# A change to a kernel

A Trainium2 kernel in Tile for eight cores. Each change is traced through the code before it is run; then its result is given, and at the end why.

## The inputs

From the reference program:

~~~python
kernel_name = 'mk_prb_d1_jaxref_r8_6d6c79'
~~~

The reference program's inputs, by name, type and shape, before any split over the cores:

~~~text
L0_attn_x: bfloat16 [4, 1024, 128]
L0_attn_in_proj_w: bfloat16 [256, 128]
L0_attn_in_proj_b: bfloat16 [256]
L0_attn_conv_w: bfloat16 [128, 1, 4]
L0_attn_conv_b: bfloat16 [128]
L0_attn_x_proj_w: bfloat16 [96, 128]
L0_attn_x_proj_b: bfloat16 [96]
L0_attn_dt_proj_w: bfloat16 [128, 64]
L0_attn_dt_proj_b: bfloat16 [128]
L0_attn_A_log: bfloat16 [1, 16]
L0_attn_D_param: bfloat16 [128]
L0_attn_out_proj_w: bfloat16 [128, 128]
L0_attn_out_proj_b: bfloat16 [128]
L0_attn_skip_proj_w: bfloat16 [128, 128]
L0_attn_skip_proj_b: bfloat16 [128]
L0_ffn_rms_w: bfloat16 [128]
L0_ffn_gate_w: bfloat16 [8, 128]
L0_ffn_W1: bfloat16 [8, 128, 512]
L0_ffn_b1: bfloat16 [8, 512]
L0_ffn_W2: bfloat16 [8, 512, 128]
L0_ffn_b2: bfloat16 [8, 128]
~~~

## The kernel

This version passes the check below.

~~~python
import numpy as np
import ml_dtypes
import concourse.bass as bass
from concourse import mybir
from concourse.libnrt import CoreAddress, logical_to_physical_core_id, get_dma_mask_from_physical
F32 = mybir.dt.float32
BF = mybir.dt.bfloat16
U32 = mybir.dt.uint32
I32 = mybir.dt.int32
AF = mybir.ActivationFunctionType
ALU = mybir.AluOpType
AX = mybir.AxisListType
ENG = mybir.EngineType
def input_shard_spec():
    return {
        "L0_attn_x": (("core_a", "core_b"), None, None),
        "L0_attn_A_log": (None, "hbm"),
    }
def kernel(tc, ins, outs):
    nc = tc.nc
    V, S, G, T, Y = nc.vector, nc.scalar, nc.gpsimd, nc.tensor, nc.sync
    out = outs[0]
    x = ins["L0_attn_x"]
    NS = 8
    PAD = 3
    NB = 15
    KS = (slice(0, 4), slice(4, 6), slice(6, 8))
    TS = ((0, 512), (512, 256), (768, 256))
    idn = np.eye(128, dtype=np.float32)
    def table(name, a):
        return nc.inline_tensor(np.ascontiguousarray(a).astype(ml_dtypes.bfloat16), name=name)
    sel = np.zeros((128, 2, 16), np.float32)
    for jj in range(2):
        for n in range(8):
            sel[64 + 8 * jj + n, jj, n] = 1.0
            sel[80 + 8 * jj + n, jj, 8 + n] = 1.0
    cmn = np.zeros((128, 4), np.float32)
    for t in range(3):
        for k in range(3 - t):
            cmn[k, t] = 1.0
    half01 = np.zeros((128, 128), np.float32)
    half01[0:2, :] = 0.5
    rep = lambda v: np.tile(np.asarray(v, np.float32)[None, :], (128, 1))
    tabA = table("tabA", np.concatenate([idn, sel.reshape(128, 32), cmn], axis=1))
    tabB = table("tabB", np.concatenate([np.triu(np.ones((128, 128)), 1), np.ones((128, 128)), rep(8 - np.arange(8)), rep(64 * np.arange(8)), rep(np.arange(16)), 0.5 * idn, half01, idn, 0 * idn, idn], axis=1))
    with (
        tc.sbuf_pool(name="cst", bufs=1) as cst,
        tc.sbuf_pool(name="big", bufs=1) as big,
        tc.sbuf_pool(name="wk", bufs=2) as wk,
        tc.psum_pool(name="pm", bufs=3) as pm,
        tc.psum_pool(name="ph", bufs=2) as ph,
        tc.psum_pool(name="pacc", bufs=1) as pacc,
        tc.manual_schedule(),
    ):
        xa = big.tile([128, 8, 128], BF, name="xa")
        w_in = cst.tile([128, 2, 128], BF, name="w_in")
        tA = cst.tile([128, 164], BF, name="tA")
        cw = cst.tile([128, 4], BF, name="cw")
        vec = cst.tile([128, 6], BF, name="vec")
        wx = cst.tile([96, 129], BF, name="wx")
        w_dt = cst.tile([128, 64], BF, name="w_dt")
        alog = cst.tile([128, NS], BF, name="alog")
        gw = cst.tile([8, 128], BF, name="gw")
        rmsb = cst.tile([8, 128], BF, name="rmsb")
        tB = cst.tile([128, 928], BF, name="tB")
        w_os = cst.tile([128, 2, 128], BF, name="w_os")
        brow = cst.tile([128, 128], BF, name="brow")
        b1p = cst.tile([128, 512], BF, name="b1p")
        b2p = cst.tile([128, 128], BF, name="b2p")
        W1 = big.tile([128, 8, 512], BF, name="W1")
        W2 = big.tile([128, 8, 512], BF, name="W2")
        col = lambda a: a.rearrange("(p o) -> p o", o=1)
        row = lambda a: a.rearrange("(o p) -> o p", o=1)
        Y.dma_start(out=xa[:, 0:4, :], in_=x[0, 0:512, :].rearrange("(p k) d -> p k d", k=4))
        S.dma_start(out=w_in[:], in_=ins["L0_attn_in_proj_w"].rearrange("(a p) d -> p a d", p=128))
        S.dma_start(out=cw[:], in_=ins["L0_attn_conv_w"].rearrange("d a k -> d (a k)"))
        Y.dma_start(out=xa[:, 4:6, :], in_=x[0, 512:768, :].rearrange("(p k) d -> p k d", k=2))
        S.dma_start(out=tA[:], in_=tabA[:, :])
        Y.dma_start(out=xa[:, 6:8, :], in_=x[0, 768:1024, :].rearrange("(p k) d -> p k d", k=2))
        Y.dma_start(out=vec[:, 0:2], in_=ins["L0_attn_in_proj_b"].rearrange("(a p) -> p a", p=128))
        Y.dma_start(out=vec[:, 2:3], in_=col(ins["L0_attn_conv_b"]))
        Y.dma_start(out=wx[:, 0:128], in_=ins["L0_attn_x_proj_w"][:, :])
        Y.dma_start(out=wx[:, 128:129], in_=col(ins["L0_attn_x_proj_b"]))
        Y.dma_start(out=w_dt[:], in_=ins["L0_attn_dt_proj_w"][:, :])
        Y.dma_start(out=vec[:, 3:4], in_=col(ins["L0_attn_dt_proj_b"]))
        Y.dma_start(out=gw[:], in_=ins["L0_ffn_gate_w"][:, :])
        Y.dma_start(out=rmsb[:], in_=ins["L0_ffn_rms_w"][:].partition_broadcast(8))
        Y.dma_start(out=tB[:], in_=tabB[:, :])
        Y.dma_start(out=alog[:], in_=ins["L0_attn_A_log"].rearrange("a n -> (a n)").partition_broadcast(128))
        Y.dma_start(out=vec[:, 4:5], in_=col(ins["L0_attn_D_param"]))
        Y.dma_start(out=vec[:, 5:6], in_=col(ins["L0_ffn_rms_w"]))
        ident = tA[:, 0:128]
        selt = tA[0:96, 128:160].rearrange("p (j n) -> p j n", j=2)
        cm = tA[0:3, 160:163]
        ustr, onesm, rv, m64, i16 = tB[:, 0:128], tB[:, 128:256], tB[:, 256:264], tB[:, 264:272], tB[:, 272:288]
        ihalf, h01 = tB[:, 288:416], tB[:, 416:544]
        t3 = tB[:, 544:928].rearrange("p (a m) -> p a m", a=3)
        S.preload_act_table_set("silu_and_others")
        wz = cst.tile([128, 512], BF, name="wz")
        V.memset(wz[:], 0.0)
        jt = T.partition_id() % 2
        jv = V.partition_id() % 2
        jg = G.partition_id() % 2
        pwarm = pm.tile([128, 512], F32, name="pwarm", tag="m")
        for _ in range(8):
            T.matmul(out=pwarm[:], lhsT=wz[:, 0:128], rhs=wz[:], start=True, stop=True)
        xnT = big.tile([128, PAD + 1024], BF, name="xnT")
        G.memset(xnT[:, 0:PAD], 0.0)
        G.memset(brow[:], 0.0)
        G.memset(b1p[:], 0.0)
        G.memset(b2p[:], 0.0)
        io = cst.tile([128, 64 * NB], F32, name="io")
        G.iota(io[:], pattern=[[1, 64 * NB]], base=0, channel_multiplier=0, allow_small_or_imprecise_dtypes=True)
        pidx = cst.tile([128, 1], F32, name="pidx")
        G.iota(pidx[:], pattern=[[0, 1]], base=0, channel_multiplier=1, allow_small_or_imprecise_dtypes=True)
        mv = cst.tile([128, 8, 2], F32, name="mv")
        rs = cst.tile([128, 8], F32, name="rs")
        nmr = cst.tile([128, 8], F32, name="nmr")
        mhalf = cst.tile([128, 8], F32, name="mhalf")
        G.memset(mhalf[:], -0.5)
        xn = big.tile([128, 8, 128], BF, name="xn")
        cwf = cst.tile([128, 4], F32, name="cwf")
        vecf = cst.tile([128, 6], F32, name="vecf")
        def stats(h):
            st = wk.tile([128, 4, 6], F32, name=f"st{h}", tag="st")
            for q in range(4):
                V.bn_stats(out=st[:, q, :], in_=xa[:, 4 * h + q, :])
            for q in range(4):
                V.bn_aggr(out=mv[:, 4 * h + q, :], in_=st[:, q, :])
            sl = slice(4 * h, 4 * h + 4)
            V.tensor_scalar(out=rs[:, sl], in0=mv[:, sl, 1], scalar1=1e-5, scalar2=None, op0=ALU.add)
            G.tensor_tensor(out=rs[:, sl], in0=rs[:, sl], in1=mhalf[:, 0:4], op=ALU.pow)
        def normalize(h, acts):
            sl = slice(4 * h, 4 * h + 4)
            V.scalar_tensor_tensor(out=nmr[:, sl], in0=mv[:, sl, 0], scalar=-1.0, in1=rs[:, sl], op0=ALU.mult, op1=ALU.mult)
            pt = pm.tile([128, 4, 128], BF, name=f"pt{h}", tag="m")
            for q in range(4):
                i = 4 * h + q
                if q in acts:
                    S.activation(out=xn[:, i, :], in_=xa[:, i, :], func=AF.Identity, scale=rs[:, i:i + 1], bias=nmr[:, i:i + 1])
                else:
                    V.tensor_scalar(out=xn[:, i, :], in0=xa[:, i, :], scalar1=mv[:, i, 0:1], scalar2=rs[:, i:i + 1], op0=ALU.subtract, op1=ALU.mult)
            for q in range(4):
                T.transpose(out=pt[:, q, :], in_=xn[:, 4 * h + q, :], identity=ident)
            return pt
        wk4 = cst.tile([128, 4, 128], BF, name="wk4")
        wT = cst.tile([128, 5, 128], BF, name="wT")
        V.tensor_copy(out=cwf[:], in_=cw[:])
        for k in range(4):
            S.activation(out=wk4[:, k, :], in_=w_in[:, 0, :], func=AF.Copy, scale=cwf[:, k:k + 1])
        pw = pm.tile([128, 6, 128], BF, name="pw", tag="m")
        for k in range(4):
            T.transpose(out=pw[:, k, :], in_=wk4[:, k, :], identity=ident)
        T.transpose(out=pw[:, 4, :], in_=w_in[:, 1, :], identity=ident)
        stats(0)
        stats(1)
        V.tensor_copy(out=vecf[:, 0:3], in_=vec[:, 0:3])
        nbw = cst.tile([128, 3], BF, name="nbw")
        V.tensor_scalar(out=nbw[:], in0=cwf[:, 0:3], scalar1=vecf[:, 0:1], scalar2=-1.0, op0=ALU.mult, op1=ALU.mult)
        pt0 = normalize(0, (3,))
        cs = cst.tile([128, 1], F32, name="cs")
        V.reduce_sum(out=cs[:], in_=cwf[:], axis=AX.X)
        T.transpose(out=pw[0:3, 5, :], in_=nbw[:, :], identity=ident)
        S.copy(out=wT[:], in_=pw[:, 0:5, :])
        bconv = cst.tile([128, 1], F32, name="bconv")
        V.scalar_tensor_tensor(out=bconv[:], in0=cs[:], scalar=vecf[:, 0:1], in1=vecf[:, 2:3], op0=ALU.mult, op1=ALU.add)
        xo = xnT[:, PAD:PAD + 512].rearrange("d (p k) -> d k p", k=4)
        V.tensor_copy(out=xo[:, 0:2, :], in_=pt0[:, 0:2, :])
        S.copy(out=xo[:, 2:4, :], in_=pt0[:, 2:4, :])
        nbT = cst.tile([3, 128], BF, name="nbT")
        V.tensor_copy(out=nbT[:], in_=pw[0:3, 5, :])
        xc = big.tile([128, 1024], BF, name="xc")
        sres = big.tile([128, 1024], BF, name="sres")
        dl = big.tile([128, 1024], F32, name="dl")
        u = big.tile([128, 1024], BF, name="u")
        def conv(h):
            b = PAD + 512 * h
            z = pm.tile([128, 512], F32, name=f"z{h}", tag="m")
            for k in range(4):
                T.matmul(out=z[:], lhsT=wT[:, k, :], rhs=xnT[:, b - 3 + k:b + 509 + k], start=(k == 0), stop=(k == 3 and h == 1))
            if h == 0:
                T.matmul(out=z[:, 0:3], lhsT=nbT[:], rhs=cm, start=False, stop=True)
            S.activation(out=xc[:, 512 * h:512 * h + 512], in_=z[:], func=AF.Silu, bias=bconv[:, 0:1])
        def resid(h):
            b = PAD + 512 * h
            prs = pm.tile([128, 512], F32, name=f"prs{h}", tag="m")
            T.matmul(out=prs[:], lhsT=wT[:, 4, :], rhs=xnT[:, b:b + 512], start=True, stop=True)
            S.activation(out=sres[:, 512 * h:512 * h + 512], in_=prs[:], func=AF.Silu, bias=vecf[:, 1:2])
        pq = ph.tile([128, 512], F32, name="pq", tag="hp")
        pqb = ph.tile([128, 1024], BF, name="pqb", tag="hp")
        wbT = cst.tile([128, 16], BF, name="wbT")
        bbc = cst.tile([16, 1], F32, name="bbc")
        wdT = cst.tile([64, 128], BF, name="wdT")
        wcT = cst.tile([128, 128], BF, name="wcT")
        bdt = cst.tile([128, 1], F32, name="bdt")
        sj = selt[:, bass.ds(jt, 1), :].rearrange("p o n -> p (o n)")
        T.transpose(out=pqb[0:64, 0:128], in_=w_dt[:, :], identity=ident)
        T.matmul(out=pq[:, 0:16], lhsT=wx[:, 0:128], rhs=sj, start=True, stop=True)
        T.matmul(out=pq[0:16, 16:17], lhsT=sj, rhs=wx[:, 128:129], start=True, stop=True)
        V.tensor_copy(out=wdT[:], in_=pqb[0:64, 0:128])
        V.tensor_copy(out=wbT[:], in_=pq[:, 0:16])
        V.tensor_copy(out=bbc[:], in_=pq[0:16, 16:17])
        pt1 = normalize(1, (3,))
        conv(0)
        T.matmul(out=pq[:, 32:160], lhsT=wx[0:64, 0:128], rhs=wdT[:], start=True, stop=True)
        T.matmul(out=pq[:, 160:161], lhsT=wdT[:], rhs=wx[0:64, 128:129], start=True, stop=True)
        for c in (1, 2):
            t0, L = TS[c]
            V.tensor_copy(out=xnT[:, PAD + t0:PAD + t0 + L].rearrange("d (p k) -> d k p", k=2), in_=pt1[:, 2 * c - 2:2 * c, :])
        gf = cst.tile([8, 128], F32, name="gf")
        gm = cst.tile([8, 1], F32, name="gm")
        ghl = cst.tile([8, 2, 128], BF, name="ghl")
        V.tensor_tensor(out=gf[:], in0=gw[:], in1=rmsb[:], op=ALU.mult)
        V.tensor_copy(out=vecf[:, 3:6], in_=vec[:, 3:6])
        V.reduce_sum(out=gm[:], in_=gf[:], axis=AX.X)
        V.tensor_copy(out=wcT[:], in_=pq[:, 32:160])
        V.tensor_scalar(out=gm[:], in0=gm[:], scalar1=1.0 / 128, scalar2=None, op0=ALU.mult)
        V.tensor_tensor(out=bdt[:], in0=pq[:, 160:161], in1=vecf[:, 3:4], op=ALU.add)
        V.tensor_scalar(out=gf[:], in0=gf[:], scalar1=gm[:, 0:1], scalar2=None, op0=ALU.subtract)
        bcd = nc.dram_tensor("bcd", [2, 16, 512], BF)
        bcs = big.tile([128, 16, 1024], BF, name="bcs")
        bcv = [cst.tile([16, 512], BF, name=f"bcv{h}") for h in range(2)]
        def rows(h):
            pb = pm.tile([16, 512], F32, name=f"pb{h}", tag="m")
            T.matmul(out=pb[:], lhsT=wbT[:], rhs=xc[:, 512 * h:512 * h + 512], start=True, stop=True)
            V.tensor_scalar(out=bcv[h][:], in0=pb[:], scalar1=bbc[:, 0:1], scalar2=None, op0=ALU.add)
            Y.dma_start(out=bcd[h, :, :], in_=bcv[h][:])
            for n0 in (0, 8, 4, 12):
                Y.dma_start(out=bcs[:, n0:n0 + 4, 512 * h:512 * h + 512], in_=bcd[h, n0:n0 + 4, :].partition_broadcast(128))
        ptx = pm.tile([128, 5, 128], BF, name="ptx", tag="m")
        for k in range(4):
            T.transpose(out=ptx[:, k, :], in_=xa[:, bass.ds(4 * jt + k, 1), :].rearrange("p o d -> p (o d)"), identity=ident)
        V.tensor_copy(out=ghl[:, 0, :], in_=gf[:])
        V.tensor_tensor(out=ghl[:, 1, :], in0=gf[:], in1=ghl[:, 0, :], op=ALU.subtract)
        resid(0)
        conv(1)
        for h in range(2):
            Y.dma_start(out=W1[:, 4 * h:4 * h + 4, :], in_=ins["L0_ffn_W1"][4 * h:4 * h + 4, :, :].rearrange("e d f -> d e f"))
        for i in range(2):
            T.transpose(out=ptx[:, 4, 8 * i:8 * i + 8], in_=ghl[:, i, :], identity=ident[0:8, 0:8])
        rows(0)
        xrT = big.tile([128, 4, 128], BF, name="xrT")
        V.tensor_copy(out=xrT[:], in_=ptx[:, 0:4, :])
        gT = cst.tile([128, 16], BF, name="gT")
        V.tensor_copy(out=gT[:], in_=ptx[:, 4, 0:16])
        resid(1)
        rows(1)
        def softplus(h):
            pdt = pm.tile([128, 512], F32, name=f"pdt{h}", tag="m")
            T.matmul(out=pdt[:], lhsT=wcT[:], rhs=xc[:, 512 * h:512 * h + 512], start=True, stop=True)
            S.activation(out=dl[:, 512 * h:512 * h + 512], in_=pdt[:], func=AF.Softplus, bias=bdt[:, 0:1])
        softplus(0)
        softplus(1)
        for h in range(2):
            Y.dma_start(out=W2[:, 4 * h:4 * h + 4, :], in_=ins["L0_ffn_W2"][4 * h:4 * h + 4, :, :].rearrange("e (p a) d -> p e (a d)", a=4))
        Y.dma_start(out=b1p[0:8, :], in_=ins["L0_ffn_b1"][:, :])
        Y.dma_start(out=b2p[0:8, :], in_=ins["L0_ffn_b2"][:, :])
        Y.dma_start(out=w_os[:, 0, :], in_=ins["L0_attn_out_proj_w"][:, :])
        Y.dma_start(out=w_os[:, 1, :], in_=ins["L0_attn_skip_proj_w"][:, :])
        Y.dma_start(out=brow[0:1, :], in_=row(ins["L0_attn_out_proj_b"]))
        Y.dma_start(out=brow[1:2, :], in_=row(ins["L0_attn_skip_proj_b"]))
        aneg = cst.tile([128, NS], F32, name="aneg")
        S.activation(out=aneg[:], in_=alog[:], func=AF.Exp)
        G.tensor_scalar(out=aneg[:], in0=aneg[:], scalar1=-1.0, scalar2=None, op0=ALU.mult)
        a = big.tile([128, NS, 1024], F32, name="a")
        def decay(n, h):
            sl = slice(512 * h, 512 * h + 512)
            S.activation(out=a[:, n, sl], in_=dl[:, sl], func=AF.Exp, scale=aneg[:, n:n + 1])
        ms = cst.tile([128, 8], F32, name="ms")
        G.tensor_tensor(out=ms[:], in0=rs[:], in1=rs[:], op=ALU.mult)
        G.tensor_tensor(out=ms[:], in0=ms[:], in1=mv[:, :, 1], op=ALU.mult)
        r2 = cst.tile([128, 8], F32, name="r2")
        G.tensor_scalar(out=r2[:], in0=ms[:], scalar1=1e-6, scalar2=None, op0=ALU.add)
        G.tensor_tensor(out=r2[:], in0=r2[:], in1=mhalf[:], op=ALU.pow)
        own = bass.ds(4 * jg, 4)
        rf = cst.tile([128, 4], F32, name="rf")
        G.tensor_tensor(out=rf[:], in0=rs[:, own], in1=r2[:, own], op=ALU.mult)
        xnr = big.tile([128, 4, 128], BF, name="xnr")
        G.tensor_tensor(out=xnr[:], in0=xn[:, own, :], in1=r2[:, own].unsqueeze(2).broadcast_to([128, 4, 128]), op=ALU.mult)
        pg = pm.tile([128, 4, 8], F32, name="pg", tag="m")
        for k in range(4):
            for i in range(2):
                T.matmul(out=pg[:, k, :], lhsT=xrT[:, k, :], rhs=gT[:, 8 * i:8 * i + 8], start=(i == 0), stop=(i == 1))
        lg = cst.tile([128, 4, 8], F32, name="lg")
        V.tensor_copy(out=lg[:], in_=pg[:])
        mx = cst.tile([128, 4], F32, name="mx")
        V.reduce_max(out=mx[:], in_=lg[:], axis=AX.X)
        b8 = lambda t: t[:].unsqueeze(2).broadcast_to([128, 4, 8])
        oh = cst.tile([128, 4, 8], F32, name="oh")
        rvb = rv.unsqueeze(1).broadcast_to([128, 4, 8])
        V.tensor_tensor(out=oh[:], in0=lg[:], in1=b8(mx), op=ALU.is_equal)
        V.tensor_tensor(out=lg[:], in0=lg[:], in1=b8(mx), op=ALU.subtract)
        V.tensor_tensor(out=oh[:], in0=oh[:], in1=rvb, op=ALU.mult)
        G.tensor_tensor(out=lg[:], in0=lg[:], in1=b8(rf), op=ALU.mult)
        m2 = cst.tile([128, 4], F32, name="m2")
        V.reduce_max(out=m2[:], in_=oh[:], axis=AX.X)
        ohb = cst.tile([128, 4, 8], BF, name="ohb")
        V.tensor_tensor(out=ohb[:], in0=rvb, in1=b8(m2), op=ALU.is_equal)
        pr = pm.tile([128, 5, 8], F32, name="pr", tag="m")
        T.matmul(out=pr[:], lhsT=wz[:, 0:128], rhs=wz[:, 0:40], start=True, stop=False)
        T.matmul(out=pr[:, 0:4, :], lhsT=ustr, rhs=ohb[:], start=False, stop=False)
        for g in range(4):
            T.matmul(out=pr[:, g + 1:5, :], lhsT=onesm, rhs=ohb[:, g:g + 1, :].broadcast_to([128, 4 - g, 8]), start=False, stop=(g == 3))
        V.tensor_tensor(out=u[:, 0:512], in0=dl[:, 0:512], in1=xc[:, 0:512], op=ALU.mult)
        nbm = cst.tile([128, 8, 8], F32, name="nbm")
        V.tensor_tensor(out=nbm[:], in0=pr[:, 4, :].unsqueeze(2).broadcast_to([128, 8, 8]), in1=m64.unsqueeze(1).broadcast_to([128, 8, 8]), op=ALU.is_gt)
        nb = cst.tile([128, 8], F32, name="nb")
        V.reduce_sum(out=nb[:], in_=nbm[:], axis=AX.X)
        ci = cst.tile([128, 8], F32, name="ci")
        V.tensor_tensor_scan(out=ci[:], data0=onesm[:, 0:8], data1=nb[:], initial=0.0, op0=ALU.mult, op1=ALU.add)
        bex = cst.tile([128, 8], F32, name="bex")
        V.tensor_tensor(out=bex[:], in0=ci[:], in1=nb[:], op=ALU.subtract)
        cmp = cst.tile([128, 16, 8], F32, name="cmp")
        V.tensor_tensor(out=cmp[:], in0=i16.unsqueeze(2).broadcast_to([128, 16, 8]), in1=ci[:].unsqueeze(1).broadcast_to([128, 16, 8]), op=ALU.is_ge)
        ps = cst.tile([128, 4, 8], F32, name="ps")
        V.scalar_tensor_tensor(out=ps[:], in0=bex[:].unsqueeze(1).broadcast_to([128, 4, 8]), scalar=64.0, in1=pr[:, 0:4, :], op0=ALU.mult, op1=ALU.add)
        eb = cst.tile([128, 16], F32, name="eb")
        V.reduce_sum(out=eb[:], in_=cmp[:], axis=AX.X)
        V.tensor_tensor(out=ps[:], in0=ps[:], in1=ohb[:], op=ALU.mult)
        ebi = cst.tile([128, 16], I32, name="ebi")
        V.tensor_scalar(out=ebi[:], in0=eb[:], scalar1=7.0, scalar2=None, op0=ALU.min)
        pos = cst.tile([128, 4], F32, name="pos")
        V.reduce_sum(out=pos[:], in_=ps[:], axis=AX.X)
        ohs = cst.tile([128, 16], BF, name="ohs")
        V.tensor_scalar(out=ohs[:], in0=eb[:], scalar1=7.0, scalar2=pidx[:, 0:1], op0=ALU.min, op1=ALU.is_equal)
        posi = cst.tile([128, 4], I32, name="posi")
        G.tensor_copy(out=posi[:], in_=pos[:])
        P = big.tile([128, 4, 64 * NB], BF, name="P")
        for g in range(4):
            V.tensor_scalar(out=P[:, g, :], in0=io[:], scalar1=pos[:, g:g + 1], scalar2=None, op0=ALU.is_equal)
        V.tensor_tensor(out=u[:, 512:1024], in0=dl[:, 512:1024], in1=xc[:, 512:1024], op=ALU.mult)
        for n in range(4):
            decay(n, 0)
        S.activation(out=lg[:], in_=lg[:], func=AF.Exp)
        HB = ((0, 8), (8, 7))
        xg = big.tile([128, 64 * NB], BF, name="xg")
        for b0, nbk in HB:
            sl = slice(64 * b0, 64 * (b0 + nbk))
            pxg = ph.tile([128, 64 * nbk], F32, name=f"pxg{b0}", tag="hp")
            for g in range(4):
                T.matmul(out=pxg[:], lhsT=xnr[:, g, :], rhs=P[:, g, sl], start=(g == 0), stop=(g == 3))
            S.activation(out=xg[:, sl], in_=pxg[:], func=AF.Copy, scale=vecf[:, 5:6])
        for n in range(4, 8):
            decay(n, 0)
        for n in range(8):
            decay(n, 1)
        _, ev = nc.values_load_multi_w_load_instructions(ebi[0:1, 0:NB], engines=[ENG.PE], min_val=0, max_val=7, skip_runtime_bounds_check_because="clamped to 7 by the min above")
        W1v = W1[:].rearrange("d e (p a) -> d e a p", a=4)
        b1v = b1p[:].rearrange("e (p a) -> e a p", a=4)
        hsb = big.tile([128, 4, 64 * NB], BF, name="hsb")
        ysb = big.tile([64, 16, 128], BF, name="ysb")
        y2d = nc.dram_tensor("y2d", [64 * NB, 128], BF)
        def up(hf, q):
            b0, nbk = HB[hf]
            hp = ph.tile([128, 64 * nbk], F32, name="hp", tag="hp")
            T.matmul(out=hp[:], lhsT=b1v[:, q, :], rhs=ohs[:, b0:b0 + nbk].unsqueeze(2).broadcast_to([128, nbk, 64]), start=True, stop=False)
            for b in range(nbk):
                T.matmul(out=hp[:, 64 * b:64 * b + 64], lhsT=W1v[:, bass.ds(ev[b0 + b], 1), q, :].rearrange("d o p -> d (o p)"), rhs=xg[:, 64 * (b0 + b):64 * (b0 + b + 1)], start=False, stop=(b == nbk - 1))
            S.activation(out=hsb[:, q, 64 * b0:64 * (b0 + nbk)], in_=hp[:], func=AF.Silu)
        y2s = {}
        def down(b):
            i, k = b // 4, b % 4
            if k == 0:
                y2s[i] = pacc.tile([64, 4, 128], F32, name=f"y2{i}", tag=f"y2{i % 2}")
            o = y2s[i][:, k, :]
            T.matmul(out=o, lhsT=ohs[:, b:b + 1].broadcast_to([128, 64]), rhs=b2p[:], start=True, stop=False)
            for q in range(4):
                T.matmul(out=o, lhsT=hsb[:, q, 64 * b:64 * b + 64], rhs=W2[:, bass.ds(ev[b], 1), 128 * q:128 * q + 128].rearrange("f o d -> f (o d)"), start=False, stop=(q == 3))
            if k == 3 or b == NB - 1:
                S.copy(out=ysb[:, 4 * i:4 * i + k + 1, :], in_=y2s[i][:, 0:k + 1, :])
                Y.dma_start(out=y2d[256 * i:256 * i + 64 * (k + 1), :].rearrange("(g p) d -> p g d", p=64), in_=ysb[:, 4 * i:4 * i + k + 1, :])
        ffn_units = [lambda q=q: up(0, q) for q in range(4)]
        for q in range(4):
            ffn_units += [lambda q=q: up(1, q), lambda q=q: down(2 * q), lambda q=q: down(2 * q + 1)]
        ffn_units += [lambda b=b: down(b) for b in range(8, NB)]
        dbu = big.tile([128, NS, 1024], BF, name="dbu")
        hst = big.tile([128, NS, 1024], BF, name="hst")
        diagD = cst.tile([128, 128], BF, name="diagD")
        got = big.tile([128, 8, 1024], BF, name="got")
        send = big.tile([128, 8, 128], BF, name="send")
        groups = [(0, 0, 2), (0, 2, 4), (0, 4, 6), (0, 6, 8), (1, 0, 4), (1, 4, 8), (2, 0, 4), (2, 4, 6), (2, 6, 8)]
        def pre(c, n0, n1, e):
            t0, L = TS[c]
            sl = slice(t0, t0 + L)
            ub = u[:, sl].unsqueeze(1).broadcast_to([128, n1 - n0, L])
            e.tensor_tensor(out=dbu[:, n0:n1, sl], in0=bcs[:, n0:n1, sl], in1=ub, op=ALU.mult)
        def scan(c, n0, n1, yp):
            t0, L = TS[c]
            for n in range(n0, n1):
                init = 0.0 if c == 0 else hst[:, n, t0 - 1:t0]
                V.tensor_tensor_scan(out=hst[:, n, t0:t0 + L], data0=a[:, n, t0:t0 + L], data1=dbu[:, n, t0:t0 + L], initial=init, op0=ALU.mult, op1=ALU.add)
            yc = wk.tile([128, n1 - n0, L], BF, name="yc", tag="yc", bufs=3)
            V.tensor_tensor(out=yc[:], in0=hst[:, n0:n1, t0:t0 + L], in1=bcs[:, 8 + n0:8 + n1, t0:t0 + L], op=ALU.mult)
            for n in range(n0, n1):
                T.matmul(out=yp[:], lhsT=ident, rhs=yc[:, n - n0, :], start=False, stop=(n == NS - 1))
        def y0(c):
            t0, L = TS[c]
            yp = pacc.tile([128, L], F32, name=f"yp{c}", tag="yp")
            T.matmul(out=yp[:], lhsT=diagD[:], rhs=xc[:, t0:t0 + L], start=True, stop=False)
            return yp
        def gated(c, yp):
            t0, L = TS[c]
            yg = cst.tile([128, L], BF, name=f"yg{c}")
            V.tensor_tensor(out=yg[:], in0=yp[:], in1=sres[:, t0:t0 + L], op=ALU.mult)
            return yg
        G.tensor_scalar(out=diagD[:], in0=ihalf, scalar1=vecf[:, 4:5], scalar2=None, op0=ALU.mult)
        pw2 = pm.tile([128, 2, 128], BF, name="pw2", tag="m")
        wT2 = cst.tile([128, 2, 128], BF, name="wT2")
        pool_pre = {(0, 4), (0, 6), (1, 0), (1, 4), (2, 0)}
        pre(*groups[0], V)
        pre(*groups[1], V)
        G.memset(got[:, :, 0:512].bitcast(U32), 0)
        for g in groups:
            if g[0:2] in pool_pre:
                pre(*g, G)
        G.memset(got[:, :, 512:1024].bitcast(U32), 0)
        yps, ygs = {}, {}
        for s, (c, n0, n1) in enumerate(groups):
            if s + 2 < len(groups) and groups[s + 2][0:2] not in pool_pre:
                pre(*groups[s + 2], V)
            if n0 == 0:
                if c:
                    ygs[c - 1] = gated(c - 1, yps[c - 1])
                yps[c] = y0(c)
            scan(c, n0, n1, yps[c])
            if s == 1:
                for i in range(2):
                    T.transpose(out=pw2[:, i, :], in_=w_os[:, i, :], identity=ident)
                V.tensor_copy(out=wT2[:, 0, :], in_=pw2[:, 0, :])
                V.tensor_scalar(out=wT2[:, 1, :], in0=pw2[:, 1, :], scalar1=0.5, scalar2=None, op0=ALU.mult)
            if s >= 2:
                for _ in range(3):
                    if ffn_units:
                        ffn_units.pop(0)()
        for f in ffn_units:
            f()
        sm = cst.tile([128, 4], F32, name="sm")
        V.reduce_sum(out=sm[:], in_=lg[:], axis=AX.X)
        V.reciprocal(out=sm[:], in_=sm[:])
        ffg = big.tile([128, 4, 128], BF, name="ffg")
        ffm = big.tile([128, 4, 128], BF, name="ffm")
        for g in range(4):
            G.indirect_dma_start(out=ffg[:, g, :], out_offset=None, in_=y2d[:, :], in_offset=bass.IndirectOffsetOnAxis(ap=posi[:, g:g + 1], axis=0))
        G.tensor_tensor(out=ffm[:], in0=ffg[:], in1=sm[:].unsqueeze(2).broadcast_to([128, 4, 128]), op=ALU.mult)
        ygs[2] = gated(2, yps[2])
        for c in range(3):
            t0, L = TS[c]
            sl = KS[c]
            K = sl.stop - sl.start
            xk = xnT[:, PAD + t0:PAD + t0 + L].rearrange("d (p k) -> d k p", k=K)
            yk = ygs[c][:].rearrange("d (p k) -> d k p", k=K)
            po = pm.tile([128, K, 128], F32, name="po", tag="m")
            T.matmul(out=po[:], lhsT=ihalf, rhs=xa[:, sl, :], start=True, stop=False)
            T.matmul(out=po[:], lhsT=h01, rhs=brow[:].unsqueeze(1).broadcast_to([128, K, 128]), start=False, stop=False)
            mc = t3[:, bass.ds(jt + (1 if c else 0), 1), :].rearrange("p o m -> p (o m)")
            for k in range(K):
                T.matmul(out=po[:, k, :], lhsT=xk[:, k, :], rhs=wT2[:, 1, :], start=False, stop=False)
            for k in range(K):
                T.matmul(out=po[:, k, :], lhsT=yk[:, k, :], rhs=wT2[:, 0, :], start=False, stop=False)
            g0 = sl.start % 4
            T.matmul(out=po[:], lhsT=mc, rhs=ffm[:, g0:g0 + K, :], start=False, stop=True)
            V.tensor_copy(out=send[:, sl, :], in_=po[:])
        with tc.collective(replica_groups=[list(range(8))], shared_outs=[got[:]], sems=3) as cc:
            for c in range(3):
                gs = slice(128 * KS[c].start, 128 * KS[c].stop)
                for arm in tc.SwitchCoreId([ENG.Pool], n=128):
                    r = arm.logical % 8
                    if r != 0:
                        tgt = logical_to_physical_core_id(arm.logical - r, 0)
                        ca = CoreAddress.from_physical(tgt)
                        mask = get_dma_mask_from_physical(arm.pa.phys, tgt)
                        cc.remote_dma(got[:, r, gs], send[:, KS[c], :].rearrange("p k d -> p (k d)"), remote_sem=cc.sems[c], pid=ca.pnc, routing_id=ca.rid, dma_engine_mask=mask)
                    else:
                        cc.wait_entry_barrier(synchronizes=[got[:, :, gs]])
                        cc.wait_inc(cc.sems[c], 3 * 16 + 4 * 8, acquire=[got[:, :, gs]])
        for c in range(3):
            sl = KS[c]
            K = sl.stop - sl.start
            gs = slice(128 * sl.start, 128 * sl.stop)
            fin = cst.tile([128, 4, K * 128], BF, name=f"fin{c}")
            V.tensor_tensor(out=fin[:, 0, :], in0=send[:, sl, :].rearrange("p k d -> p (k d)"), in1=got[:, 1, gs], op=ALU.add)
            gv = got[:, :, gs].rearrange("p (b h) t -> p b h t", h=2)
            V.tensor_tensor(out=fin[:, 1:4, :], in0=gv[:, 1:4, 0, :], in1=gv[:, 1:4, 1, :], op=ALU.add)
            t0 = TS[c][0]
            Y.dma_start(out=out[:, t0:t0 + 128 * K, :].rearrange("b (p k) d -> p b (k d)", k=K), in_=fin[:])
~~~

## The check

Each version is built for the chip and then run in the instruction-level simulator with its race detector on. The run must end, and the outputs must be finite and agree with the reference within bounds. A version can fail by a data race, a semaphore race, a deadlock, NaN or inf, wrong values, a read of memory that it has not written, or a refusal by the build. The simulator fills memory that was never written with NaN and refuses most reads of bytes that still belong to an earlier tile. Tile gives a tile its slot at its first write; tiles of one tag take their slots in the order in which the code first writes them, while other ready work may be reordered; a deadlock over slots is found when the kernel is built.

## Change 1, to the kernel above

~~~diff
--- before.py
+++ after.py
@@ -47,9 +47,9 @@
         tc.sbuf_pool(name="cst", bufs=1) as cst,
         tc.sbuf_pool(name="big", bufs=1) as big,
         tc.sbuf_pool(name="wk", bufs=2) as wk,
-        tc.psum_pool(name="pm", bufs=3) as pm,
+        tc.psum_pool(name="pm", bufs=4) as pm,
         tc.psum_pool(name="ph", bufs=2) as ph,
-        tc.psum_pool(name="pacc", bufs=1) as pacc,
+        tc.psum_pool(name="pacc", bufs=2) as pacc,
         tc.manual_schedule(),
     ):
         xa = big.tile([128, 8, 128], BF, name="xa")
@@ -71,24 +71,33 @@
         W2 = big.tile([128, 8, 512], BF, name="W2")
         col = lambda a: a.rearrange("(p o) -> p o", o=1)
         row = lambda a: a.rearrange("(o p) -> o p", o=1)
+        V.memset(b1p[:], 0.0)
+        V.memset(brow[:], 0.0)
+        V.memset(b2p[:], 0.0)
         Y.dma_start(out=xa[:, 0:4, :], in_=x[0, 0:512, :].rearrange("(p k) d -> p k d", k=4))
         S.dma_start(out=w_in[:], in_=ins["L0_attn_in_proj_w"].rearrange("(a p) d -> p a d", p=128))
+        S.dma_start(out=tA[:], in_=tabA[:, :])
         S.dma_start(out=cw[:], in_=ins["L0_attn_conv_w"].rearrange("d a k -> d (a k)"))
         Y.dma_start(out=xa[:, 4:6, :], in_=x[0, 512:768, :].rearrange("(p k) d -> p k d", k=2))
-        S.dma_start(out=tA[:], in_=tabA[:, :])
         Y.dma_start(out=xa[:, 6:8, :], in_=x[0, 768:1024, :].rearrange("(p k) d -> p k d", k=2))
         Y.dma_start(out=vec[:, 0:2], in_=ins["L0_attn_in_proj_b"].rearrange("(a p) -> p a", p=128))
         Y.dma_start(out=vec[:, 2:3], in_=col(ins["L0_attn_conv_b"]))
+        Y.dma_start(out=gw[:], in_=ins["L0_ffn_gate_w"][:, :])
+        Y.dma_start(out=rmsb[:], in_=ins["L0_ffn_rms_w"][:].partition_broadcast(8))
         Y.dma_start(out=wx[:, 0:128], in_=ins["L0_attn_x_proj_w"][:, :])
         Y.dma_start(out=wx[:, 128:129], in_=col(ins["L0_attn_x_proj_b"]))
         Y.dma_start(out=w_dt[:], in_=ins["L0_attn_dt_proj_w"][:, :])
         Y.dma_start(out=vec[:, 3:4], in_=col(ins["L0_attn_dt_proj_b"]))
-        Y.dma_start(out=gw[:], in_=ins["L0_ffn_gate_w"][:, :])
-        Y.dma_start(out=rmsb[:], in_=ins["L0_ffn_rms_w"][:].partition_broadcast(8))
+        Y.dma_start(out=vec[:, 4:5], in_=col(ins["L0_attn_D_param"]))
+        Y.dma_start(out=vec[:, 5:6], in_=col(ins["L0_ffn_rms_w"]))
         Y.dma_start(out=tB[:], in_=tabB[:, :])
         Y.dma_start(out=alog[:], in_=ins["L0_attn_A_log"].rearrange("a n -> (a n)").partition_broadcast(128))
-        Y.dma_start(out=vec[:, 4:5], in_=col(ins["L0_attn_D_param"]))
-        Y.dma_start(out=vec[:, 5:6], in_=col(ins["L0_ffn_rms_w"]))
+        Y.dma_start(out=w_os[:, 0, :], in_=ins["L0_attn_out_proj_w"][:, :])
+        Y.dma_start(out=w_os[:, 1, :], in_=ins["L0_attn_skip_proj_w"][:, :])
+        Y.dma_start(out=brow[0:1, :], in_=row(ins["L0_attn_out_proj_b"]))
+        Y.dma_start(out=brow[1:2, :], in_=row(ins["L0_attn_skip_proj_b"]))
+        Y.dma_start(out=b1p[0:8, :], in_=ins["L0_ffn_b1"][:, :])
+        Y.dma_start(out=b2p[0:8, :], in_=ins["L0_ffn_b2"][:, :])
         ident = tA[:, 0:128]
         selt = tA[0:96, 128:160].rearrange("p (j n) -> p j n", j=2)
         cm = tA[0:3, 160:163]
@@ -106,9 +115,6 @@
             T.matmul(out=pwarm[:], lhsT=wz[:, 0:128], rhs=wz[:], start=True, stop=True)
         xnT = big.tile([128, PAD + 1024], BF, name="xnT")
         G.memset(xnT[:, 0:PAD], 0.0)
-        G.memset(brow[:], 0.0)
-        G.memset(b1p[:], 0.0)
-        G.memset(b2p[:], 0.0)
         io = cst.tile([128, 64 * NB], F32, name="io")
         G.iota(io[:], pattern=[[1, 64 * NB]], base=0, channel_multiplier=0, allow_small_or_imprecise_dtypes=True)
         pidx = cst.tile([128, 1], F32, name="pidx")
@@ -145,34 +151,16 @@
             return pt
         wk4 = cst.tile([128, 4, 128], BF, name="wk4")
         wT = cst.tile([128, 5, 128], BF, name="wT")
-        V.tensor_copy(out=cwf[:], in_=cw[:])
-        for k in range(4):
-            S.activation(out=wk4[:, k, :], in_=w_in[:, 0, :], func=AF.Copy, scale=cwf[:, k:k + 1])
-        pw = pm.tile([128, 6, 128], BF, name="pw", tag="m")
-        for k in range(4):
-            T.transpose(out=pw[:, k, :], in_=wk4[:, k, :], identity=ident)
-        T.transpose(out=pw[:, 4, :], in_=w_in[:, 1, :], identity=ident)
-        stats(0)
-        stats(1)
-        V.tensor_copy(out=vecf[:, 0:3], in_=vec[:, 0:3])
-        nbw = cst.tile([128, 3], BF, name="nbw")
-        V.tensor_scalar(out=nbw[:], in0=cwf[:, 0:3], scalar1=vecf[:, 0:1], scalar2=-1.0, op0=ALU.mult, op1=ALU.mult)
-        pt0 = normalize(0, (3,))
-        cs = cst.tile([128, 1], F32, name="cs")
-        V.reduce_sum(out=cs[:], in_=cwf[:], axis=AX.X)
-        T.transpose(out=pw[0:3, 5, :], in_=nbw[:, :], identity=ident)
-        S.copy(out=wT[:], in_=pw[:, 0:5, :])
-        bconv = cst.tile([128, 1], F32, name="bconv")
-        V.scalar_tensor_tensor(out=bconv[:], in0=cs[:], scalar=vecf[:, 0:1], in1=vecf[:, 2:3], op0=ALU.mult, op1=ALU.add)
-        xo = xnT[:, PAD:PAD + 512].rearrange("d (p k) -> d k p", k=4)
-        V.tensor_copy(out=xo[:, 0:2, :], in_=pt0[:, 0:2, :])
-        S.copy(out=xo[:, 2:4, :], in_=pt0[:, 2:4, :])
-        nbT = cst.tile([3, 128], BF, name="nbT")
-        V.tensor_copy(out=nbT[:], in_=pw[0:3, 5, :])
+        xrT = big.tile([128, 4, 128], BF, name="xrT")
         xc = big.tile([128, 1024], BF, name="xc")
         sres = big.tile([128, 1024], BF, name="sres")
         dl = big.tile([128, 1024], F32, name="dl")
         u = big.tile([128, 1024], BF, name="u")
+        pt = {}
+        def warm(n):
+            w = pm.tile([128, 512], F32, name="warm", tag="m")
+            for _ in range(n):
+                T.matmul(out=w[:], lhsT=wz[:, 0:128], rhs=wz[:], start=True, stop=True)
         def conv(h):
             b = PAD + 512 * h
             z = pm.tile([128, 512], F32, name=f"z{h}", tag="m")
@@ -186,6 +174,50 @@
             prs = pm.tile([128, 512], F32, name=f"prs{h}", tag="m")
             T.matmul(out=prs[:], lhsT=wT[:, 4, :], rhs=xnT[:, b:b + 512], start=True, stop=True)
             S.activation(out=sres[:, 512 * h:512 * h + 512], in_=prs[:], func=AF.Silu, bias=vecf[:, 1:2])
+        bcd = nc.dram_tensor("bcd", [2, 16, 512], BF)
+        bcs = big.tile([128, 16, 1024], BF, name="bcs")
+        bcv = [cst.tile([16, 512], BF, name=f"bcv{h}") for h in range(2)]
+        def rows(h):
+            pb = pm.tile([16, 512], F32, name=f"pb{h}", tag="m")
+            T.matmul(out=pb[:], lhsT=wbT[:], rhs=xc[:, 512 * h:512 * h + 512], start=True, stop=True)
+            V.tensor_scalar(out=bcv[h][:], in0=pb[:], scalar1=bbc[:, 0:1], scalar2=None, op0=ALU.add)
+            Y.dma_start(out=bcd[h, :, :], in_=bcv[h][:])
+            for n0 in (0, 8, 4, 12):
+                Y.dma_start(out=bcs[:, n0:n0 + 4, 512 * h:512 * h + 512], in_=bcd[h, n0:n0 + 4, :].partition_broadcast(128))
+        def softplus(h):
+            pdt = pm.tile([128, 512], F32, name=f"pdt{h}", tag="m")
+            T.matmul(out=pdt[:], lhsT=wcT[:], rhs=xc[:, 512 * h:512 * h + 512], start=True, stop=True)
+            S.activation(out=dl[:, 512 * h:512 * h + 512], in_=pdt[:], func=AF.Softplus, bias=bdt[:, 0:1])
+        ptx = pm.tile([128, 5, 128], BF, name="ptx", tag="m")
+        for k in range(4):
+            T.transpose(out=ptx[:, k, :], in_=xa[:, bass.ds(4 * jt + k, 1), :].rearrange("p o d -> p (o d)"), identity=ident)
+        stats(0)
+        V.tensor_copy(out=cwf[:], in_=cw[:])
+        for k in range(4):
+            S.activation(out=wk4[:, k, :], in_=w_in[:, 0, :], func=AF.Copy, scale=cwf[:, k:k + 1])
+        pw = pm.tile([128, 6, 128], BF, name="pw", tag="m")
+        T.transpose(out=pw[:, 4, :], in_=w_in[:, 1, :], identity=ident)
+        for k in range(4):
+            T.transpose(out=pw[:, k, :], in_=wk4[:, k, :], identity=ident)
+        stats(1)
+        pt[0] = normalize(0, (3,))
+        S.copy(out=wT[:], in_=pw[:, 0:5, :])
+        V.tensor_copy(out=vecf[:, 0:3], in_=vec[:, 0:3])
+        cs = cst.tile([128, 1], F32, name="cs")
+        V.reduce_sum(out=cs[:], in_=cwf[:], axis=AX.X)
+        nbw = cst.tile([128, 3], BF, name="nbw")
+        V.tensor_scalar(out=nbw[:], in0=cwf[:, 0:3], scalar1=vecf[:, 0:1], scalar2=-1.0, op0=ALU.mult, op1=ALU.mult)
+        bconv = cst.tile([128, 1], F32, name="bconv")
+        V.scalar_tensor_tensor(out=bconv[:], in0=cs[:], scalar=vecf[:, 0:1], in1=vecf[:, 2:3], op0=ALU.mult, op1=ALU.add)
+        T.transpose(out=pw[0:3, 5, :], in_=nbw[:, :], identity=ident)
+        xo = xnT[:, PAD:PAD + 512].rearrange("d (p k) -> d k p", k=4)
+        V.tensor_copy(out=xo[:, 0:2, :], in_=pt[0][:, 0:2, :])
+        S.copy(out=xo[:, 2:4, :], in_=pt[0][:, 2:4, :])
+        nbT = cst.tile([3, 128], BF, name="nbT")
+        V.tensor_copy(out=nbT[:], in_=pw[0:3, 5, :])
+        warm(2)
+        conv(0)
+        pt[1] = normalize(1, (3,))
         pq = ph.tile([128, 512], F32, name="pq", tag="hp")
         pqb = ph.tile([128, 1024], BF, name="pqb", tag="hp")
         wbT = cst.tile([128, 16], BF, name="wbT")
@@ -200,68 +232,41 @@
         V.tensor_copy(out=wdT[:], in_=pqb[0:64, 0:128])
         V.tensor_copy(out=wbT[:], in_=pq[:, 0:16])
         V.tensor_copy(out=bbc[:], in_=pq[0:16, 16:17])
-        pt1 = normalize(1, (3,))
-        conv(0)
         T.matmul(out=pq[:, 32:160], lhsT=wx[0:64, 0:128], rhs=wdT[:], start=True, stop=True)
         T.matmul(out=pq[:, 160:161], lhsT=wdT[:], rhs=wx[0:64, 128:129], start=True, stop=True)
-        for c in (1, 2):
-            t0, L = TS[c]
-            V.tensor_copy(out=xnT[:, PAD + t0:PAD + t0 + L].rearrange("d (p k) -> d k p", k=2), in_=pt1[:, 2 * c - 2:2 * c, :])
+        for c, e in ((1, V.tensor_copy), (2, S.copy)):
+            t0, L = TS[c]
+            e(out=xnT[:, PAD + t0:PAD + t0 + L].rearrange("d (p k) -> d k p", k=2), in_=pt[1][:, 2 * c - 2:2 * c, :])
+        V.tensor_copy(out=vecf[:, 3:6], in_=vec[:, 3:6])
+        V.tensor_copy(out=wcT[:], in_=pq[:, 32:160])
+        V.tensor_tensor(out=bdt[:], in0=pq[:, 160:161], in1=vecf[:, 3:4], op=ALU.add)
+        rows(0)
+        for h in range(2):
+            Y.dma_start(out=W1[:, 4 * h:4 * h + 4, :], in_=ins["L0_ffn_W1"][4 * h:4 * h + 4, :, :].rearrange("e d f -> d e f"))
+        conv(1)
         gf = cst.tile([8, 128], F32, name="gf")
         gm = cst.tile([8, 1], F32, name="gm")
         ghl = cst.tile([8, 2, 128], BF, name="ghl")
         V.tensor_tensor(out=gf[:], in0=gw[:], in1=rmsb[:], op=ALU.mult)
-        V.tensor_copy(out=vecf[:, 3:6], in_=vec[:, 3:6])
         V.reduce_sum(out=gm[:], in_=gf[:], axis=AX.X)
-        V.tensor_copy(out=wcT[:], in_=pq[:, 32:160])
         V.tensor_scalar(out=gm[:], in0=gm[:], scalar1=1.0 / 128, scalar2=None, op0=ALU.mult)
-        V.tensor_tensor(out=bdt[:], in0=pq[:, 160:161], in1=vecf[:, 3:4], op=ALU.add)
         V.tensor_scalar(out=gf[:], in0=gf[:], scalar1=gm[:, 0:1], scalar2=None, op0=ALU.subtract)
-        bcd = nc.dram_tensor("bcd", [2, 16, 512], BF)
-        bcs = big.tile([128, 16, 1024], BF, name="bcs")
-        bcv = [cst.tile([16, 512], BF, name=f"bcv{h}") for h in range(2)]
-        def rows(h):
-            pb = pm.tile([16, 512], F32, name=f"pb{h}", tag="m")
-            T.matmul(out=pb[:], lhsT=wbT[:], rhs=xc[:, 512 * h:512 * h + 512], start=True, stop=True)
-            V.tensor_scalar(out=bcv[h][:], in0=pb[:], scalar1=bbc[:, 0:1], scalar2=None, op0=ALU.add)
-            Y.dma_start(out=bcd[h, :, :], in_=bcv[h][:])
-            for n0 in (0, 8, 4, 12):
-                Y.dma_start(out=bcs[:, n0:n0 + 4, 512 * h:512 * h + 512], in_=bcd[h, n0:n0 + 4, :].partition_broadcast(128))
-        ptx = pm.tile([128, 5, 128], BF, name="ptx", tag="m")
-        for k in range(4):
-            T.transpose(out=ptx[:, k, :], in_=xa[:, bass.ds(4 * jt + k, 1), :].rearrange("p o d -> p (o d)"), identity=ident)
         V.tensor_copy(out=ghl[:, 0, :], in_=gf[:])
+        V.tensor_copy(out=xrT[:], in_=ptx[:, 0:4, :])
         V.tensor_tensor(out=ghl[:, 1, :], in0=gf[:], in1=ghl[:, 0, :], op=ALU.subtract)
-        resid(0)
-        conv(1)
-        for h in range(2):
-            Y.dma_start(out=W1[:, 4 * h:4 * h + 4, :], in_=ins["L0_ffn_W1"][4 * h:4 * h + 4, :, :].rearrange("e d f -> d e f"))
         for i in range(2):
             T.transpose(out=ptx[:, 4, 8 * i:8 * i + 8], in_=ghl[:, i, :], identity=ident[0:8, 0:8])
-        rows(0)
-        xrT = big.tile([128, 4, 128], BF, name="xrT")
-        V.tensor_copy(out=xrT[:], in_=ptx[:, 0:4, :])
         gT = cst.tile([128, 16], BF, name="gT")
         V.tensor_copy(out=gT[:], in_=ptx[:, 4, 0:16])
-        resid(1)
-        rows(1)
-        def softplus(h):
-            pdt = pm.tile([128, 512], F32, name=f"pdt{h}", tag="m")
-            T.matmul(out=pdt[:], lhsT=wcT[:], rhs=xc[:, 512 * h:512 * h + 512], start=True, stop=True)
-            S.activation(out=dl[:, 512 * h:512 * h + 512], in_=pdt[:], func=AF.Softplus, bias=bdt[:, 0:1])
+        resid(0)
+        pg = ph.tile([128, 4, 8], F32, name="pg", tag="hp")
+        for k in range(4):
+            for i in range(2):
+                T.matmul(out=pg[:, k, :], lhsT=xrT[:, k, :], rhs=gT[:, 8 * i:8 * i + 8], start=(i == 0), stop=(i == 1))
         softplus(0)
         softplus(1)
-        for h in range(2):
-            Y.dma_start(out=W2[:, 4 * h:4 * h + 4, :], in_=ins["L0_ffn_W2"][4 * h:4 * h + 4, :, :].rearrange("e (p a) d -> p e (a d)", a=4))
-        Y.dma_start(out=b1p[0:8, :], in_=ins["L0_ffn_b1"][:, :])
-        Y.dma_start(out=b2p[0:8, :], in_=ins["L0_ffn_b2"][:, :])
-        Y.dma_start(out=w_os[:, 0, :], in_=ins["L0_attn_out_proj_w"][:, :])
-        Y.dma_start(out=w_os[:, 1, :], in_=ins["L0_attn_skip_proj_w"][:, :])
-        Y.dma_start(out=brow[0:1, :], in_=row(ins["L0_attn_out_proj_b"]))
-        Y.dma_start(out=brow[1:2, :], in_=row(ins["L0_attn_skip_proj_b"]))
         aneg = cst.tile([128, NS], F32, name="aneg")
         S.activation(out=aneg[:], in_=alog[:], func=AF.Exp)
-        G.tensor_scalar(out=aneg[:], in0=aneg[:], scalar1=-1.0, scalar2=None, op0=ALU.mult)
         a = big.tile([128, NS, 1024], F32, name="a")
         def decay(n, h):
             sl = slice(512 * h, 512 * h + 512)
@@ -277,10 +282,11 @@
         G.tensor_tensor(out=rf[:], in0=rs[:, own], in1=r2[:, own], op=ALU.mult)
         xnr = big.tile([128, 4, 128], BF, name="xnr")
         G.tensor_tensor(out=xnr[:], in0=xn[:, own, :], in1=r2[:, own].unsqueeze(2).broadcast_to([128, 4, 128]), op=ALU.mult)
-        pg = pm.tile([128, 4, 8], F32, name="pg", tag="m")
-        for k in range(4):
-            for i in range(2):
-                T.matmul(out=pg[:, k, :], lhsT=xrT[:, k, :], rhs=gT[:, 8 * i:8 * i + 8], start=(i == 0), stop=(i == 1))
+        diagD = cst.tile([128, 128], BF, name="diagD")
+        G.tensor_scalar(out=diagD[:], in0=ihalf, scalar1=vecf[:, 4:5], scalar2=None, op0=ALU.mult)
+        got = big.tile([128, 8, 1024], BF, name="got")
+        G.memset(got[:, :, 0:512].bitcast(U32), 0)
+        G.tensor_scalar(out=aneg[:], in0=aneg[:], scalar1=-1.0, scalar2=None, op0=ALU.mult)
         lg = cst.tile([128, 4, 8], F32, name="lg")
         V.tensor_copy(out=lg[:], in_=pg[:])
         mx = cst.tile([128, 4], F32, name="mx")
@@ -291,17 +297,19 @@
         V.tensor_tensor(out=oh[:], in0=lg[:], in1=b8(mx), op=ALU.is_equal)
         V.tensor_tensor(out=lg[:], in0=lg[:], in1=b8(mx), op=ALU.subtract)
         V.tensor_tensor(out=oh[:], in0=oh[:], in1=rvb, op=ALU.mult)
-        G.tensor_tensor(out=lg[:], in0=lg[:], in1=b8(rf), op=ALU.mult)
+        V.tensor_tensor(out=lg[:], in0=lg[:], in1=b8(rf), op=ALU.mult)
         m2 = cst.tile([128, 4], F32, name="m2")
         V.reduce_max(out=m2[:], in_=oh[:], axis=AX.X)
         ohb = cst.tile([128, 4, 8], BF, name="ohb")
         V.tensor_tensor(out=ohb[:], in0=rvb, in1=b8(m2), op=ALU.is_equal)
-        pr = pm.tile([128, 5, 8], F32, name="pr", tag="m")
+        pr = ph.tile([128, 5, 8], F32, name="pr", tag="hp")
         T.matmul(out=pr[:], lhsT=wz[:, 0:128], rhs=wz[:, 0:40], start=True, stop=False)
         T.matmul(out=pr[:, 0:4, :], lhsT=ustr, rhs=ohb[:], start=False, stop=False)
         for g in range(4):
             T.matmul(out=pr[:, g + 1:5, :], lhsT=onesm, rhs=ohb[:, g:g + 1, :].broadcast_to([128, 4 - g, 8]), start=False, stop=(g == 3))
-        V.tensor_tensor(out=u[:, 0:512], in0=dl[:, 0:512], in1=xc[:, 0:512], op=ALU.mult)
+        rows(1)
+        for h in range(2):
+            Y.dma_start(out=W2[:, 4 * h:4 * h + 4, :], in_=ins["L0_ffn_W2"][4 * h:4 * h + 4, :, :].rearrange("e (p a) d -> p e (a d)", a=4))
         nbm = cst.tile([128, 8, 8], F32, name="nbm")
         V.tensor_tensor(out=nbm[:], in0=pr[:, 4, :].unsqueeze(2).broadcast_to([128, 8, 8]), in1=m64.unsqueeze(1).broadcast_to([128, 8, 8]), op=ALU.is_gt)
         nb = cst.tile([128, 8], F32, name="nb")
@@ -325,13 +333,14 @@
         V.tensor_scalar(out=ohs[:], in0=eb[:], scalar1=7.0, scalar2=pidx[:, 0:1], op0=ALU.min, op1=ALU.is_equal)
         posi = cst.tile([128, 4], I32, name="posi")
         G.tensor_copy(out=posi[:], in_=pos[:])
+        V.tensor_tensor(out=u[:, 0:512], in0=dl[:, 0:512], in1=xc[:, 0:512], op=ALU.mult)
         P = big.tile([128, 4, 64 * NB], BF, name="P")
         for g in range(4):
             V.tensor_scalar(out=P[:, g, :], in0=io[:], scalar1=pos[:, g:g + 1], scalar2=None, op0=ALU.is_equal)
         V.tensor_tensor(out=u[:, 512:1024], in0=dl[:, 512:1024], in1=xc[:, 512:1024], op=ALU.mult)
-        for n in range(4):
+        S.activation(out=lg[:], in_=lg[:], func=AF.Exp)
+        for n in range(6):
             decay(n, 0)
-        S.activation(out=lg[:], in_=lg[:], func=AF.Exp)
         HB = ((0, 8), (8, 7))
         xg = big.tile([128, 64 * NB], BF, name="xg")
         for b0, nbk in HB:
@@ -340,10 +349,9 @@
             for g in range(4):
                 T.matmul(out=pxg[:], lhsT=xnr[:, g, :], rhs=P[:, g, sl], start=(g == 0), stop=(g == 3))
             S.activation(out=xg[:, sl], in_=pxg[:], func=AF.Copy, scale=vecf[:, 5:6])
-        for n in range(4, 8):
+        for n in range(6, 8):
             decay(n, 0)
-        for n in range(8):
-            decay(n, 1)
+        resid(1)
         _, ev = nc.values_load_multi_w_load_instructions(ebi[0:1, 0:NB], engines=[ENG.PE], min_val=0, max_val=7, skip_runtime_bounds_check_because="clamped to 7 by the min above")
         W1v = W1[:].rearrange("d e (p a) -> d e a p", a=4)
         b1v = b1p[:].rearrange("e (p a) -> e a p", a=4)
@@ -361,7 +369,7 @@
         def down(b):
             i, k = b // 4, b % 4
             if k == 0:
-                y2s[i] = pacc.tile([64, 4, 128], F32, name=f"y2{i}", tag=f"y2{i % 2}")
+                y2s[i] = pm.tile([64, 4, 128], F32, name=f"y2{i}", tag="m")
             o = y2s[i][:, k, :]
             T.matmul(out=o, lhsT=ohs[:, b:b + 1].broadcast_to([128, 64]), rhs=b2p[:], start=True, stop=False)
             for q in range(4):
@@ -375,8 +383,6 @@
         ffn_units += [lambda b=b: down(b) for b in range(8, NB)]
         dbu = big.tile([128, NS, 1024], BF, name="dbu")
         hst = big.tile([128, NS, 1024], BF, name="hst")
-        diagD = cst.tile([128, 128], BF, name="diagD")
-        got = big.tile([128, 8, 1024], BF, name="got")
         send = big.tile([128, 8, 128], BF, name="send")
         groups = [(0, 0, 2), (0, 2, 4), (0, 4, 6), (0, 6, 8), (1, 0, 4), (1, 4, 8), (2, 0, 4), (2, 4, 6), (2, 6, 8)]
         def pre(c, n0, n1, e):
@@ -403,37 +409,35 @@
             yg = cst.tile([128, L], BF, name=f"yg{c}")
             V.tensor_tensor(out=yg[:], in0=yp[:], in1=sres[:, t0:t0 + L], op=ALU.mult)
             return yg
-        G.tensor_scalar(out=diagD[:], in0=ihalf, scalar1=vecf[:, 4:5], scalar2=None, op0=ALU.mult)
-        pw2 = pm.tile([128, 2, 128], BF, name="pw2", tag="m")
-        wT2 = cst.tile([128, 2, 128], BF, name="wT2")
         pool_pre = {(0, 4), (0, 6), (1, 0), (1, 4), (2, 0)}
         pre(*groups[0], V)
         pre(*groups[1], V)
-        G.memset(got[:, :, 0:512].bitcast(U32), 0)
         for g in groups:
             if g[0:2] in pool_pre:
                 pre(*g, G)
         G.memset(got[:, :, 512:1024].bitcast(U32), 0)
+        pw2 = pm.tile([128, 2, 128], BF, name="pw2", tag="m")
+        for i in range(2):
+            T.transpose(out=pw2[:, i, :], in_=w_os[:, i, :], identity=ident)
+        wT2 = cst.tile([128, 2, 128], BF, name="wT2")
+        S.copy(out=wT2[:, 0, :], in_=pw2[:, 0, :])
+        S.mul(out=wT2[:, 1, :], in_=pw2[:, 1, :], mul=0.5)
         yps, ygs = {}, {}
+        quota = {0: 4, 1: 6, 2: 6, 3: 7}
         for s, (c, n0, n1) in enumerate(groups):
             if s + 2 < len(groups) and groups[s + 2][0:2] not in pool_pre:
                 pre(*groups[s + 2], V)
             if n0 == 0:
-                if c:
-                    ygs[c - 1] = gated(c - 1, yps[c - 1])
                 yps[c] = y0(c)
             scan(c, n0, n1, yps[c])
-            if s == 1:
-                for i in range(2):
-                    T.transpose(out=pw2[:, i, :], in_=w_os[:, i, :], identity=ident)
-                V.tensor_copy(out=wT2[:, 0, :], in_=pw2[:, 0, :])
-                V.tensor_scalar(out=wT2[:, 1, :], in0=pw2[:, 1, :], scalar1=0.5, scalar2=None, op0=ALU.mult)
-            if s >= 2:
-                for _ in range(3):
-                    if ffn_units:
-                        ffn_units.pop(0)()
-        for f in ffn_units:
-            f()
+            if n0 == 0 and c:
+                ygs[c - 1] = gated(c - 1, yps[c - 1])
+            for _ in range(quota.get(s, 0)):
+                if ffn_units:
+                    ffn_units.pop(0)()
+            if s == 3:
+                for n in range(8):
+                    decay(n, 1)
         sm = cst.tile([128, 4], F32, name="sm")
         V.reduce_sum(out=sm[:], in_=lg[:], axis=AX.X)
         V.reciprocal(out=sm[:], in_=sm[:])
~~~

### Trace

1. The diff, in order.
- Pools: `pm` goes from 3 to 4 bufs, `pacc` from 1 to 2.
- Loads: the zero fills of `b1p`, `brow`, `b2p` move from G to V, ahead of the DMAs. `tA`, `gw`, `rmsb`, `vec`, `w_os`, `brow`, `b1p`, `b2p` loads are reordered.
- Front part: `ptx` is first written before `pw`; `pt` becomes a dict; `warm(2)` adds a tile of tag "m"; `conv(0)` precedes `normalize(1)`.
- Middle: `rows(0)` precedes `conv(1)`; `pg` and `pr` move to `ph` tag "hp"; `rows(1)` and `resid(1)` go later; one `lg` multiply moves from G to V.
- Pool queue: `diagD` and the first `got` memset move before the negation of `aneg`.
- Back part: `y2` tiles move to tag "m"; `pw2` is evacuated by S; `decay(n, 1)` runs at s == 3; `gated(c - 1)` follows the first scan of chunk c; the FFN units follow `quota`.

2. PSUM space. Before: 3 + 2 + three `pacc` tags (y20, y21, yp) = 8 banks. After: 4 + 2 + 2 (only "yp" is left in `pacc`) = 8 banks. The largest tiles, such as `y2` at 4*128*4 = 2048 bytes, are one bank. PSUM fits exactly. No SBUF tile is added, so no sum is needed there.

3. Moved fills. `V.memset(b1p[:], 0.0)` is now traced before `Y.dma_start(out=b1p[0:8, :], ...)`, and the same holds for `brow` and `b2p`. The overlap is a tracked write-after-write, so the rows land after the zeros. Rows 8 to 127 are zero for the 128-row contraction in `up` and `down`.

4. Names at first use. `rows` closes over `wbT` and `bbc`, both written before `rows(0)`. `softplus` needs `wcT` and `bdt`, written just before `rows(0)`. `conv(0)` needs `wT`, `bconv`, `nbT` and `xnT[:, 0:515]`; S writes `wT`, V writes `bconv` and `nbT`, G writes the pad, V and S write the 512 columns, all above the call. `conv(1)` reads columns 512 to 1026; the loop over `(1, V.tensor_copy), (2, S.copy)` fills 515 to 1026 first. `vecf[:, 3:6]` is copied before `bdt` and `diagD` use it. Inside `normalize`, `pt` is a local tile, so the outer dict does not interfere.

5. Can tag "m" deadlock, since `ptx` stays live for long? First writes run pwarm, ptx, pw, pt0, warm, z0, pt1, pb0, z1, prs0, pdt0, pdt1, pb1, prs1, pw2, y2. `ptx` ends only at `V.tensor_copy(out=gT[:], in_=ptx[:, 4, 0:16])`, after `conv(1)`. If slots were taken strictly in rotation, z0 would want ptx's slot and T would block ahead of the `ghl` transposes.

6. The rotation reading does not fit. Slots come from a free pool, and the earlier code also had `pb0` three tiles after `ptx` in three slots while `pb0`'s V read preceded the V reads of `ptx`; rotation would already have locked there. With free slots: at `warm`, pwarm is finished, so its slot serves. At z0, `ptx` is held, but `pw` ends at the `nbT` copy and `pt0` at the `xo` copies, both traced earlier. At pt1, pb0, z1 and prs0, everything except `ptx` has its last reader traced earlier or at most one tile pending behind an S activation. At least one slot can always come free without a later instruction.

7. Tag "hp": pq, pqb, pg, pr, pxg0, pxg8, hp. `pqb` ends at the `wdT` copy, `pq` at `bdt`; both precede `pg`. `pg` ends at `V.tensor_copy(out=lg[:], in_=pg[:])`. `pr` ends at the `ps` operation, which needs no later T work. The two `pxg` tiles follow. Closed by those readers.

8. Accumulation bits. The Trainium skill's PSUM page says a `first_mm` matmul clears the whole bank on the written quadrants. `pg` completes each i = 0, i = 1 pair before the next k starts, and finished data is not erased. `pr` has one start over all 40 columns, then only `start=False`. In `pw`, the transpose into slice 5 now follows the read of slices 0 to 4 into `wT`; a transpose only overwrites its own even-length aligned run. `y2` holds four sequential groups, each closed before the next start.

9. PSUM conflicts. V and S both read `pt[1]`'s one bank (4*128*2 = 1024 bytes), and S now reads `pw2`. The first pair shares a tile, and same-bank pairs of two engines are serialized there. Two yp tiles have separate banks.

10. yp lifetime. At s = 4, `y0(1)` takes the second slot; `scan(1, 0..4)` runs, then `gated(0)` reads yp0, whose last matmul (n = 7) was at s = 3. At s = 6, `y0(2)` takes yp0's slot, released at s = 4; then `gated(1)` reads yp1, finished at s = 5. The final `ygs[2]` line remains. No tile needs a third slot.

11. FFN count: 4 + 4*3 + 7 = 23 units; the quota gives 4 + 6 + 6 + 7 = 23, so dropping the trailing loop loses nothing. At s = 0 `up(0, 0..3)` fills half 0 of `hsb`; at s = 1 `up(1,0)`, `down(0)`, `down(1)`, `up(1,1)`, `down(2)`, `down(3)`; `down(8..14)` come at s = 3 after `up(1,3)`. Tile y23 covers b = 12 to 14, rows 768 to 959 of `y2d`. One y2 accumulator is being filled at a time, so four "m" slots suffice, and all rows precede the gather.

12. Late decays. Does `scan` read `a` before it is written? Chunk 0 reads columns 0 to 511; `decay(n, 0)` covers n 0 to 5 and 6 to 7 before the loop. Chunk 1 starts at s = 4, after `decay(n, 1)` for all eight n at the end of s = 3. On S these follow the `up` activations and `ysb` copies, which wait on T, which waits on V's chunk 0 scans, which need only earlier decays. No cycle forms. `resid(1)` precedes the loop, so `gated(1)` has its `sres`.

13. Pool queue. `aneg` is negated before any `decay` call; the second `got` memset and the three collective rounds are as before. `rf` is written by G before V's `lg` multiply, whose operands are SBUF from partition 0. Semaphore arithmetic, 3*16 + 4*8, is untouched.

14. New operands. `S.mul(out=..., in_=pw2[:, 1, :], mul=0.5)` reads bf16 PSUM and writes SBUF, legal for ScalarE. The keyword `mul` cannot be confirmed from the printed lines; this is a small residual risk. `S.copy` already takes `out=` and `in_=`.

15. Forecast: no fault was found. The riskiest access is z0's first write while `ptx` is held; the `nbT` and `xo` copies that release `pw` and `pt0` close it. The version should pass.

Verdict before the run: it passes the check (chance of passing: 85 in 100).

### Result

The version passed the check.

## Why change 1 passed

A near version read memory that it had not written, or went out of bounds:

~~~text
concourse.bass_interp.WorkerFailure: Worker process crashed during simulation: 1 (exit code 1), 2 (exit code 1), 3 (exit code 1), 4 (exit code 1), 5 (exit code 1), 6 (exit code 1), 7 (exit code 1), 8 (exit code 1)
Worker 1 raised RuntimeError: Attempt to read data for sbuf tensor a_349 (id: 60) accessed memory that's uninitialized
(The other workers' errors are in this exception's `raised`, and on stderr.)
~~~

From that version to this one (the hunks that bear on the fault; 5 others are left out):

~~~diff
--- before.py
+++ after.py
@@ -436,6 +436,7 @@
                 if ffn_units:
                     ffn_units.pop(0)()
-        for n in range(8):
-            decay(n, 1)
+            if s == 3:
+                for n in range(8):
+                    decay(n, 1)
         sm = cst.tile([128, 4], F32, name="sm")
         V.reduce_sum(out=sm[:], in_=lg[:], axis=AX.X)
~~~

The easiest place to break was the second-half decays. The change removes the loop of `decay(n, 1)` that stood before the scans and puts it inside the group loop, under `if s == 3:`. `scan` reads `a[:, n, t0:t0 + L]`; for c = 1 and 2 these are columns 512 to 1023, which only `decay(n, 1)` writes. Groups 0 to 3 belong to chunk 0 and `(1, 0, 4)` is s = 4, so all eight decays are traced before the first read of those columns.

In the near version the loop `for n in range(8): decay(n, 1)` stood after the whole group loop. Its chunk 1 and chunk 2 scans then come before the only writes, so there is no earlier write to depend on. The message names "sbuf tensor a_349" as "uninitialized". The instruction is not named; likely it is the first scan at s = 4. The five other hunks are not printed; they are left out above as not bearing on the fault.

The deciding rule comes from the code, with the message agreeing: the write must be traced before the read, since tracking cannot order a read behind a write that comes later in the program. That the other differing lines alone would pass is not run.

On a chip. No chip run of this version is shown, and a pass in the simulator leaves that open.

The trace in hindsight. Step 12 decided it: `decay(n, 1)` "at the end of s = 3" against chunk 1 at s = 4. Step 15 instead ranked the first write of z0 as riskiest, though the near run broke at the place of step 12.

Step 8 is false in "a transpose only overwrites its own even-length aligned run": by the Trainium skill's PSUM page such a transpose also clears the bank's bits; harmless, since `pw` takes transposes alone. Step 6 is more cautious than it needs to be for prs0 in "everything except `ptx`": the `gT` copy precedes `resid(0)`, so `ptx` has its last reader traced there too. Step 5's list of first writes is incomplete: the three `po` tiles also take tag "m", after the y2 tiles; this is harmless, since the readers of all earlier tiles are traced before them.

Step 14's doubt over the keyword `mul` is settled by the pass, as is the slot question of steps 5 to 7.

To carry over. When producer calls move into or past an unrolled loop, find the iteration that first reads their columns and check that the writes are traced before it.
